# A change to a kernel

A Trainium2 kernel in raw Bass. Each change is traced through the code before it is run; then its result is given, and at the end why.

## The inputs

From the reference program:

~~~python
kernel_name = 'mk_adaln_d1_jaxref_r8_610ca8'
~~~

The reference program's inputs, by name, type and shape:

~~~text
L0_attn_hidden_states: float32 [1, 1024, 512]
L0_attn_scales_q: float32 [4, 4096]
L0_attn_scales_k: float32 [4, 1024]
L0_attn_scales_v: float32 [4, 1024]
L0_attn_scales_o: float32 [32, 512]
L0_attn_qw_q: int32 [512, 4096]
L0_attn_qw_k: int32 [512, 1024]
L0_attn_qw_v: int32 [512, 1024]
L0_attn_qw_o: int32 [4096, 512]
L0_ffn_W_gate: float16 [1792, 512]
L0_ffn_W_up: float16 [1792, 512]
L0_ffn_W_down: float16 [512, 1792]
L0_c: float32 [1, 512]
L0_wmod: float32 [512, 3072]
~~~

## The kernel

This version passes the check below. Parts that the changes do not touch are left out, as marked.

~~~python
from contextlib import ExitStack
import concourse.bass as bass
from concourse import mybir
ALU = mybir.AluOpType
ACT = mybir.ActivationFunctionType
AX = mybir.AxisListType
F32 = mybir.dt.float32
F32R = mybir.dt.float32r
BF16 = mybir.dt.bfloat16
F16 = mybir.dt.float16
I32 = mybir.dt.int32
P = 128
S, H = 1024, 512
NH, NKV, HD = 32, 8, 128
HPG = NH // NKV
M = 1792
KT = H // P
ST = S // P
QB = 512
NB = S // QB
TPB = QB // P
UNITS = NB * HPG
TILES = UNITS * TPB
JOBS = 2 + 2 * HPG
JWK, JWV, JWQ, JWO = 0, 1, 2, 2 + HPG
SCALE = float(HD) ** -0.5
EPS = 1e-5
# ... lines 28 to 30 left out
def f32(ap):
    return ap.bitcast(F32)
class Allocator:
    def __init__(self, nc, ctx):
# ... lines 35 to 148 stand in the diff
        sbuf, psum, sem = al.sbuf, al.psum, al.sem
# ... lines 150 to 159 stand in the diff
        w_full = sbuf("w_full", [P, 2, H])
        qT_hi, qT_lo = sbuf("qT_hi", [P, 2, QB], F32R), sbuf("qT_lo", [P, 2, QB], F32R)
        swapped, roped = sbuf("swapped", [P, QB]), sbuf("roped", [P, QB])
        cosed, sined = sbuf("cosed", [P, QB]), sbuf("sined", [P, QB])
# ... lines 164 to 179 stand in the diff
        k_proj, k_swapped, k_cos, k_sin, k_roped, k_hi_done, k_lo_done = (
            sem(n) for n in ("k_proj", "k_swapped", "k_cos", "k_sin", "k_roped", "k_hi_done", "k_lo_done"))
        v_proj, v_copied, v_turned, v_hi_done, v_lo_done = (
            sem(n) for n in ("v_proj", "v_copied", "v_turned", "v_hi_done", "v_lo_done"))
        q_proj, q_swapped, q_cos, q_sin, q_roped, q_hi_done, q_lo_done = (
            sem(n) for n in ("q_proj", "q_swapped", "q_cos", "q_sin", "q_roped", "q_hi_done", "q_lo_done"))
        scores_ready, max_ready, probs_ready = sem("scores_ready"), sem("max_ready"), sem("probs_ready")
        turn_ready, turn_hi, turn_lo = sem("turn_ready"), sem("turn_hi"), sem("turn_lo")
        recip_ready, r_stored, r_loaded = sem("recip_ready"), sem("r_stored"), sem("r_loaded")
        ctx_ready, ctx_scaled, ctx_hi_done, ctx_lo_done = (
            sem(n) for n in ("ctx_ready", "ctx_scaled", "ctx_hi_done", "ctx_lo_done"))
        out_ready, out_added = sem("out_ready"), sem("out_added")
        block = ctx.enter_context(nc.Block())
# ... lines 193 to 201 left out
        AHEAD = JWO
# ... lines 203 to 246 left out
        KEYS, VALUES = [ps[:, 0, :], ps[:, 1, :]], [ps[:, 2, :], ps[:, 3, :]]
        VTURN = ps[:, 4:6, :].rearrange("p a n -> p (a n)")
        @block.sync
        def _(sp):
            def load_job(g, k, slot):
                sp.dma_start(w_int[:, slot, :], wjobs[g, k]).then_inc(w_loaded[slot], 16)
                sp.dma_start(w_scale[:, slot, :], sjobs[g, k].partition_broadcast(P)).then_inc(w_loaded[slot], 16)
            def spread_recip(g, u, loads):
                sp.wait_ge(recip_ready, g * UNITS + u + 1)
                sp.dma_start(r_scratch[u % 2].rearrange("(t p) -> p t", p=P), row_recip[:, u % 2, :],
                             allow_slow_non_contiguous=True).then_inc(r_stored, 16)
                for job in loads:
# ... lines 259 to 265 stand in the diff
                if k == 1:
                    sp.dma_start(cosT[:, :], cos_dram).then_inc(tables_loaded, 16)
                    sp.dma_start(sinT[:, :], sin_dram).then_inc(tables_loaded, 16)
            for g, k, number, slot in all_jobs(0, False)[:2]:
                sp.wait_ge(w_dequant, number - 1)
                load_job(g, k, slot)
            def body(g, first, last):
                jobs = [(x[0], x[1]) for x in all_jobs(g, last)[2:]]
                if not last:
                    jobs += [(g + 1, JWO), (g + 1, JWO + 1)]
                for u in range(UNITS):
# ... lines 277 to 289 stand in the diff
                pool.tensor_tensor(lo, w_full[:, slot, :], f32(hi), ALU.subtract).then_inc(w_lo_done, 1)
            def q_add(unit):
                pool.wait_ge(q_sin, unit + 1)
                pool.tensor_tensor(roped[:, :], cosed[:, :], sined[:, :], ALU.add).then_inc(q_roped, 1)
            def ctx_lo_part(g, u):
# ... lines 295 to 301 stand in the diff
                for u in range(UNITS):
                    if not (last and u == UNITS - 1):
# ... lines 304 to 317 left out
        def _(act):
            def w_hi(number, k, slot):
                act.wait_ge(w_dequant, number + 1)
                act.copy(w_parts(k)[0], w_full[:, slot, :]).then_inc(w_hi_done, 1)
# ... lines 322 to 339 left out
            def k_swap(g, half):
                act.wait_ge(k_proj, g * NB + half + 1)
                if half:
                    act.wait_ge(k_sin, g * NB + half)
                swap_halves(KEYS[half]).then_inc(k_swapped, 1)
            def k_hi(g, half):
                act.wait_ge(k_roped, g * NB + half + 1)
                act.copy(kT_hi[:, half * QB:(half + 1) * QB], roped_k[:, half, :]).then_inc(k_hi_done, 1)
            def v_copy(g, half):
                act.wait_ge(v_proj, g * NB + half + 1)
                act.copy(vT[:, half * QB:(half + 1) * QB], VALUES[half]).then_inc(v_copied, 1)
# ... lines 351 to 357 stand in the diff
            k_swap(0, 1)
            k_hi(0, 1)
            v_copy(0, 0)
            v_copy(0, 1)
            q_swap(0, CTX)
            v_hi_part(0)
            q_hi(0, 0)
            def body(g, first, last):
                for n in range(TILES):
# ... lines 367 to 375 left out
                    if 2 <= t < 2 + len(jobs):
                        _, k, number, slot = jobs[t - 2]
# ... lines 378 to 403 left out
        def _(dve):
            def dequant(g, k, number, slot, count):
                dve.wait_ge(w_loaded[slot], count * 32)
                if not (isinstance(number, int) and number < 2):
                    dve.wait_ge(w_lo_done, number - 1)
                dve.scalar_tensor_tensor(out=w_full[:, slot, :], in0=w_int[:, slot, :], scalar=-ZERO,
                                         in1=w_scale[:, slot, :], op0=ALU.add, op1=ALU.mult).then_inc(w_dequant, 1)
# ... lines 411 to 443 left out
            def turn(g, n):
                for c, j0, nj in chunks_of(n):
                    hi, lo = turned_parts(n, j0, nj)
                    dve.wait_ge(turn_hi, g * CHUNKS + c + 1)
                    dve.tensor_tensor(lo, chunk(c % 2, nj), f32(hi), ALU.subtract).then_inc(turn_lo, 1)
            def recip(g, u):
                dve.wait_ge(probs_ready, g * TILES + (u + 1) * TPB)
                dve.reciprocal(row_recip[:, u % 2, :], row_sum[:, u % 2, :]).then_inc(recip_ready, 1)
            def ctx_scale(g, u):
                dve.wait_ge(ctx_ready, g * UNITS + u + 1)
                dve.wait_ge(r_loaded, (g * UNITS + u + 1) * 16)
                dve.wait_ge(ctx_lo_done, g * UNITS + u + 1)
                dve.tensor_tensor(ctx_full[:, :], CTX, r_spread[:, u % 2, :], ALU.mult).then_inc(ctx_scaled, 1)
# ... lines 457 to 471 stand in the diff
                pending = None
                for n in range(TILES):
                    u, t = n // TPB, n % TPB
                    width = (u // HPG * TPB + t + 1) * P
                    more = not (last and u == UNITS - 1)
# ... lines 477 to 485 left out
                    if t == 0 and more:
                        q_rope(g * UNITS + u + 1, (u + 1) % UNITS, PROJ)
                    if t == 2 and more:
                        q_lo_part(g * UNITS + u + 1, u + 1)
                    jobs = jobs_in(g, u, last)
                    if 1 <= t < 1 + len(jobs):
                        gj, k, number, slot = jobs[t - 1]
                        before = sum(len(x) for x in JOBS_IN[:u]) + t - 1
# ... lines 494 to 499 stand in the diff
                if not last:
                    k_rope(g + 1, 0)
                turn(g, TILES - 2)
                if not last:
                    k_rope(g + 1, 1)
                    k_lo_part(g + 1, 0)
# ... lines 506 to 511 stand in the diff
                else:
                    for i in range(TPB):
                        out_add(NKV * ST - TPB + i, TPB + i, ps[:, i, :])
            over_groups(dve, body)
        @block.tensor
        def _(pe):
            def projected(out, w_hi, w_lo, b, tiles=range(KT)):
                c = slice(b * QB, (b + 1) * QB)
                for kt in tiles:
                    pe.matmul(out, w_hi[:, kt, :], hT_hi[:, kt, c], start=(kt == 0), stop=False)
                    pe.matmul(out, w_hi[:, kt, :], hT_lo[:, kt, c], start=False, stop=False)
                    mm = pe.matmul(out, w_lo[:, kt, :], hT_hi[:, kt, c], start=False, stop=(kt == KT - 1))
                return mm
# ... lines 525 to 553 left out
            def times_v(g, u, side):
# ... lines 555 to 563 left out
                for j in range(tiles):
# ... lines 565 to 567 left out
                    mm = pe.matmul(CTX[:, c], v_lo[:, j, :], pT_hi[:, at, c], start=False, stop=(j == tiles - 1))
                if side == 1:
                    mm.then_inc(ctx_ready, 1)
            def project_out(tt, out):
                q = slice(tt * P, (tt + 1) * P)
                for h in range(HPG):
                    pe.matmul(out, ctx_hi[:, h, q], wo_hi[h][:, :], start=(h == 0), stop=False)
                    pe.matmul(out, ctx_hi[:, h, q], wo_lo[h][:, :], start=False, stop=False)
                    mm = pe.matmul(out, ctx_lo[:, h, q], wo_hi[h][:, :], start=False, stop=(h == HPG - 1))
                mm.then_inc(out_ready, 1)
            def keys(g):
                for half in range(NB):
                    projected(KEYS[half], wk_hi, wk_lo, half).then_inc(k_proj, 1)
            def values(g, half):
                if half == 0 and not (isinstance(g, int) and g == 0):
                    pe.wait_ge(probs_ready, g * TILES)
                projected(VALUES[half], wv_hi, wv_lo, half).then_inc(v_proj, 1)
            def turn_values(g):
                pe.wait_ge(v_copied, (g + 1) * NB)
# ... lines 587 to 595 stand in the diff
            pe.wait_ge(w_lo_done, 3)
            projected(CTX, wq_hi[0], wq_lo[0], 0).then_inc(q_proj, 1)
            pe.wait_ge(w_lo_done, 4)
# ... lines 599 to 604 stand in the diff
                    u, t = n // TPB, n % TPB
                    if n + 1 < TILES:
                        scores(g, n + 1)
                    elif not last:
                        pe.wait_ge(probs_ready, g * TILES + n)
                        keys(g + 1)
# ... lines 611 to 623 left out
                    if quarters:
                        w = (u + 2) % UNITS
                        if quarters[0] == 0:
# ... lines 627 to 630 left out
                            if u + 2 >= UNITS:
                                k = JWQ + w % HPG
                                number = [x[2] for x in all_jobs(g, last) if x[1] == k][0]
                                pe.wait_ge(w_lo_done, number + 1)
                        mm = projected(PROJ, wq_hi[w % HPG], wq_lo[w % HPG], w // HPG, quarters)
                        if quarters[-1] == KT - 1:
                            mm.then_inc(q_proj, 1)
                    if n:
                        turn(g, n - 1)
# ... lines 640 to 645 stand in the diff
                times_v(g, UNITS - 1, 1)
                if not last:
# ... lines 648 to 650 left out
                else:
                    pe.wait_ge(ctx_lo_done, 1 + NKV * UNITS)
# ... lines 653 to 723 stand in the diff
        mid_hi = [sbuf(f"ffn_mid_hi{s}", [P, QB], F32R) for s in range(2)]
# ... lines 725 to 731 stand in the diff
        block = ctx.enter_context(nc.Block())
        PAIRS = MT // 2
        def over_steps(eng, body, first=0, after=None):
            for b in range(NB):
# ... lines 736 to 738 left out
                with eng.Fori(first, PAIRS - 1) as i:
# ... lines 740 to 743 left out
                if after is not None:
# ... lines 745 to 752 stand in the diff
                        return
                    i_next = 0
                else:
                    i_next = i + 1
# ... lines 757 to 767 stand in the diff
                m = b * MT + i * 2 + s
                act.wait_ge(gate_up, m + 1)
                act.activation(gated[:, s, :], ps[:, 2 * s, :], ACT.Silu).then_inc(silued, 1)
                act.wait_ge(product, m + 1)
                act.copy(mid_hi[s][:, :], mid[:, s, :]).then_inc(hi_done, 1)
            over_steps(act, body)
        @block.vector
        def _(dve):
            def cast_gu(count, s):
                dve.wait_ge(loaded[s], count * 16)
                dve.tensor_copy(w_gu[s][:, :, :].rearrange("p a n -> p (a n)"), raw[:, s, 0:2 * H]).then_inc(gu_cast, 1)
            def cast_down(s):
                dve.tensor_copy(w_down[s][:, :], raw[:, s, 2 * H:3 * H]).then_inc(down_cast, 1)
            def body(b, i, s):
                m = b * MT + i * 2 + s
                end = isinstance(i, int) and i == PAIRS - 1 and b == NB - 1
                dve.wait_ge(silued, m + 1)
                dve.tensor_tensor(mid[:, s, :], gated[:, s, :], ps[:, 2 * s + 1, :], ALU.mult).then_inc(product, 1)
                if not end:
                    cast_gu(b * PAIRS + i + 2, s)
                if not (end and s == 1):
                    if not (isinstance(m, int) and m == 0):
                        dve.wait_ge(down, m)
                    cast_down(1 - s)
                dve.wait_ge(hi_done, m + 1)
                dve.tensor_tensor(mid_lo[s][:, :], mid[:, s, :], f32(mid_hi[s][:, :]), ALU.subtract).then_inc(lo_done, 1)
            def after(b):
                dve.wait_ge(down, (b + 1) * MT)
                for t in range(TPB):
                    i = b * TPB + t
                    dve.tensor_tensor(fin[:, t, :], ps[:, 4 + t, :], gate, ALU.mult).then_inc(scaled, 1)
                    dve.wait_ge(scaled, i + 1)
                    dve.tensor_tensor(x[:, i, :], x[:, i, :], fin[:, t, :], ALU.add).then_inc(added, 1)
            cast_gu(1, 0)
            cast_gu(1, 1)
            cast_down(0)
            over_steps(dve, body, first=1, after=after)
        @block.tensor
        def _(pe):
# ... lines 807 to 819 left out
            def project_down(m, s, first=False, last=False):
                pe.wait_ge(lo_done, m + 1)
                for t in range(TPB):
                    q = slice(t * P, (t + 1) * P)
                    pe.matmul(ps[:, 4 + t, :], mid_hi[s][:, q], w_down[s][:, :], start=first, stop=False)
                    mm = pe.matmul(ps[:, 4 + t, :], mid_lo[s][:, q], w_down[s][:, :], start=False, stop=last)
# ... lines 826 to 838 left out
def build(nc, x, wmod, c, wjobs, sjobs, ffn, cos, sin, ident_dram, masks_dram, r_scratch, out):
    ctx = ExitStack()
    with ctx:
        al = Allocator(nc, ctx)
        hT_hi, hT_lo = al.sbuf("hT_hi", [P, KT, S], F32R), al.sbuf("hT_lo", [P, KT, S], F32R)
# ... lines 844 to 863 stand in the diff
    import numpy as np
    import concourse.bacc as bacc
    from concourse.bass_utils import run_bass_kernel_spmd
    def by_head(w, heads):
        return w.reshape(-1, P, heads, HD).transpose(2, 1, 0, 3).reshape(heads, P, -1)
# ... lines 869 to 875 left out
    wjobs = jobs(by_head(array(L0_attn_qw_k), NKV), by_head(array(L0_attn_qw_v), NKV),
                 by_head(array(L0_attn_qw_q), NH), array(L0_attn_qw_o).reshape(NH, HD, H))
    sjobs = jobs(scale_by_head(array(L0_attn_scales_k), NKV), scale_by_head(array(L0_attn_scales_v), NKV),
# ... lines 879 to 881 left out
    ffn = np.ascontiguousarray(np.concatenate(
# ... lines 883 to 886 left out
    cos = np.ascontiguousarray(np.concatenate([np.cos(angle), np.cos(angle)], axis=1).T.astype(np.float32))
    sin = np.ascontiguousarray(np.concatenate([-np.sin(angle), np.sin(angle)], axis=1).T.astype(np.float32))
    bf16 = mybir.dt.np(BF16)
    masks = np.zeros((P, 2, P), bf16)
# ... lines 891 to 897 left out
    r_scratch = nc.dram_tensor("r_scratch", (2, QB), F32, kind="Internal").ap()
# ... lines 899 to 903 left out
~~~

## The check

Each version is built for the chip and then run in the instruction-level simulator with its race detector on. The run must end, and the outputs must be finite and agree with the reference within bounds. A version can fail by a data race, a semaphore race, a deadlock, NaN or inf, wrong values, a read of memory that it has not written, or a refusal by the build. The simulator fills memory that was never written with NaN and refuses most reads of bytes that still belong to an earlier tile. The race detector takes semaphore waits and drains, with what follows from them, as order. Queue order serves between TensorE's matmuls and transposes, except in the row-tile case below; on another engine it does not order a compute instruction's write after an earlier compute instruction's read, whatever the distance. It also counts as data races, when nothing orders them, two engines on one PSUM bank and 32-partition quadrant, reads included; two matmuls from different row tiles of one tiling mode into one bank and quadrant; and two Pool instructions in which different Q7 cores both read or both write the same 16 partitions, the cores being counted from each operand's start partition. A wait on an engine's compute instruction covers its earlier compute instructions. Most reads of SBUF or PSUM bytes last written under another tensor's name are refused, padding included.

## Change 1, to the kernel above

~~~diff
--- before.py
+++ after.py
@@ -35,114 +35,88 @@
         self.nc, self.ctx = nc, ctx
     def sbuf(self, name, shape, dt=F32):
         return self.ctx.enter_context(self.nc.sbuf_tensor(name, shape, dt))
+    def sbuf_shared(self, name, shape, shared_shape=None):
+        with self.nc.sbuf_tensor(name + "_place", shared_shape or shape, F32) as place:
+            pass
+        return self.sbuf(name, shape, F32R), place
     def psum(self, name, shape, dt=F32):
         return self.ctx.enter_context(self.nc.psum_tensor(name, shape, dt))
     def sem(self, name):
         return self.ctx.enter_context(self.nc.semaphore(name))
-def normalise_phase(nc, tag, x_dram, x_sb, wmod_dram, c_dram, ident, hT_hi, hT_lo):
-    ctx = ExitStack()
-    with ctx:
-        al = Allocator(nc, ctx)
-        sbuf, psum, sem = al.sbuf, al.psum, (lambda n: al.sem(tag + n))
-        wmod = sbuf(tag + "wmod", [P, KT, 2 * H])
-        c_col, c_silu = sbuf(tag + "c_col", [P, KT]), sbuf(tag + "c_silu", [P, KT])
-        mod, scale1 = sbuf(tag + "mod", [P, 2 * KT]), sbuf(tag + "scale1", [P, KT])
-        x = x_sb if x_sb is not None else sbuf(tag + "x", [P, ST, H])
-        stats, mv = sbuf(tag + "stats", [P, ST, 6]), sbuf(tag + "mv", [P, ST, 2])
-        std, rstd = sbuf(tag + "std", [P, ST]), sbuf(tag + "rstd", [P, ST])
-        xn = sbuf(tag + "xn", [P, ST, H])
-        z = sbuf(tag + "z", [P, 2, QB])
-        ps_mod, ps_t = psum(tag + "ps_mod", [P, 512]), psum(tag + "ps_t", [P, 2, 512])
-        mod_loaded, silu_done, mod_ready, mod_copied = (sem(n) for n in ("mod_loaded", "silu_done", "mod_ready",
-                                                                         "mod_copied"))
-        x_loaded = [sem(f"x_loaded{b}") for b in range(NB)]
-        stats_done, aggr_done, var_done, std_done, rstd_done, xn_done = (
-            sem(n) for n in ("stats_done", "aggr_done", "var_done", "std_done", "rstd_done", "xn_done"))
-        turned, modulated, hi_done, lo_done = (sem(n) for n in ("turned", "modulated", "hi_done", "lo_done"))
-        block = ctx.enter_context(nc.Block())
-        @block.sync
-        def _(sp):
-            if x_sb is None:
-                for b in range(NB):
-                    sp.dma_start(x[:, b * TPB:(b + 1) * TPB, :],
-                                 x_dram[b * QB:(b + 1) * QB, :].rearrange("(t p) n -> p t n", p=P))\
-                        .then_inc(x_loaded[b], 16)
-        @block.gpsimd
-        def _(pool):
-            pool.dma_start(c_col[:, :], c_dram).then_inc(mod_loaded, 16)
-            pool.dma_start(wmod[:, :, :], wmod_dram.rearrange("(t p) n -> p t n", p=P)).then_inc(mod_loaded, 16)
-        @block.vector
-        def _(dve):
-            for b in range(NB):
-                tiles = range(b * TPB, (b + 1) * TPB)
-                if x_sb is None:
-                    dve.wait_ge(x_loaded[b], 16)
-                for i in tiles:
-                    dve.bn_stats(stats[:, i, :], x[:, i, :]).then_inc(stats_done, 1)
-                for i in tiles:
-                    dve.wait_ge(stats_done, i + 1)
-                    dve.bn_aggr(mv[:, i, :], stats[:, i, :]).then_inc(aggr_done, 1)
-                half = slice(b * TPB, (b + 1) * TPB)
-                dve.wait_ge(aggr_done, (b + 1) * TPB)
-                dve.tensor_scalar(std[:, half], mv[:, half, 1], EPS, None, ALU.add).then_inc(var_done, 1)
-                dve.wait_ge(std_done, b + 1)
-                dve.reciprocal(rstd[:, half], std[:, half]).then_inc(rstd_done, 1)
-                dve.wait_ge(rstd_done, b + 1)
-                for i in tiles:
-                    dve.tensor_scalar(xn[:, i, :], x[:, i, :], mv[:, i, 0:1], rstd[:, i:i + 1],
-                                      ALU.subtract, ALU.mult).then_inc(xn_done, 1)
-            dve.wait_ge(mod_ready, 1)
-            dve.tensor_copy(mod[:, :], ps_mod[:, 0:2 * KT]).then_inc(mod_copied, 1)
-            dve.tensor_scalar(scale1[:, :], ps_mod[:, KT:2 * KT], 1.0, None, ALU.add).then_inc(mod_copied, 1)
-            for n in range(NB * KT):
-                b, kt = n // KT, n % KT
-                c = slice(b * QB, (b + 1) * QB)
-                dve.wait_ge(hi_done, n + 1)
-                dve.tensor_tensor(hT_lo[:, kt, c], z[:, n % 2, :], f32(hT_hi[:, kt, c]),
-                                  ALU.subtract).then_inc(lo_done, 1)
-        @block.scalar
-        def _(act):
-            for b in range(NB):
-                half = slice(b * TPB, (b + 1) * TPB)
-                act.wait_ge(var_done, b + 1)
-                act.activation(std[:, half], std[:, half], ACT.Sqrt).then_inc(std_done, 1)
-            act.wait_ge(mod_loaded, 32)
-            act.activation(c_silu[:, :], c_col[:, :], ACT.Silu).then_inc(silu_done, 1)
-            act.wait_ge(mod_copied, 2)
-            for n in range(NB * KT):
-                b, kt = n // KT, n % KT
-                act.wait_ge(turned, n + 1)
-                if n >= 2:
-                    act.wait_ge(lo_done, n - 1)
-                act.activation(z[:, n % 2, :], ps_t[:, n % 2, :], ACT.Identity, bias=mod[:, kt:kt + 1],
-                               scale=scale1[:, kt:kt + 1]).then_inc(modulated, 1)
-                act.wait_ge(modulated, n + 1)
-                act.copy(hT_hi[:, kt, b * QB:(b + 1) * QB], z[:, n % 2, :]).then_inc(hi_done, 1)
-        @block.tensor
-        def _(pe):
-            pe.wait_ge(silu_done, 1)
-            for j in range(2 * KT):
-                for kt in range(KT):
-                    mm = pe.matmul(ps_mod[:, j:j + 1], wmod[:, kt, j * P:(j + 1) * P], c_silu[:, kt:kt + 1],
-                                   start=(kt == 0), stop=(kt == KT - 1))
-            mm.then_inc(mod_ready, 1)
-            for n in range(NB * KT):
-                b, kt = n // KT, n % KT
-                if kt == 0:
-                    pe.wait_ge(xn_done, (b + 1) * TPB)
-                if n >= 2:
-                    pe.wait_ge(modulated, n - 1)
-                for t in range(TPB):
-                    mm = pe.transpose(ps_t[:, n % 2, t * P:(t + 1) * P], xn[:, b * TPB + t, kt * P:(kt + 1) * P],
-                                      ident[:, :])
-                mm.then_inc(turned, 1)
+class Normalise:
+    def __init__(self, nc, al, tag, x, xn, z, banks, shift, scale1, ident, hT_hi, hT_lo):
+        self.nc, self.x, self.xn, self.z, self.banks, self.shift, self.scale1 = nc, x, xn, z, banks, shift, scale1
+        self.ident, self.hT_hi, self.hT_lo = ident, hT_hi, hT_lo
+        self.stats, self.mv = al.sbuf(tag + "stats", [P, ST, 6]), al.sbuf(tag + "mv", [P, ST, 2])
+        self.var, self.std = al.sbuf(tag + "var", [P, ST]), al.sbuf(tag + "std", [P, ST])
+        self.rstd, self.fix = al.sbuf(tag + "rstd", [P, ST]), al.sbuf(tag + "fix", [P, ST])
+        (self.stats_done, self.aggr_done, self.var_done, self.std_done, self.rstd_done, self.xn_done, self.turned,
+         self.modulated, self.hi_done, self.lo_done) = (
+            al.sem(tag + n) for n in ("stats_done", "aggr_done", "var_done", "std_done", "rstd_done", "xn_done",
+                                      "turned", "modulated", "hi_done", "lo_done"))
+    def tokens_dve(self, dve, b):
+        x, mv, var, std, rstd, fix = self.x, self.mv, self.var, self.std, self.rstd, self.fix
+        tiles, half = range(b * TPB, (b + 1) * TPB), slice(b * TPB, (b + 1) * TPB)
+        for i in tiles:
+            dve.bn_stats(self.stats[:, i, :], x[:, i, :]).then_inc(self.stats_done, 1)
+        for i in tiles:
+            dve.wait_ge(self.stats_done, i + 1)
+            dve.bn_aggr(mv[:, i, :], self.stats[:, i, :]).then_inc(self.aggr_done, 1)
+        dve.wait_ge(self.aggr_done, (b + 1) * TPB)
+        dve.tensor_scalar(var[:, half], mv[:, half, 1], EPS, None, ALU.add).then_inc(self.var_done, 1)
+        step = 5 * b
+        dve.wait_ge(self.std_done, b + 1)
+        dve.reciprocal(rstd[:, half], std[:, half]).then_inc(self.rstd_done, 1)
+        dve.wait_ge(self.rstd_done, step + 1)
+        dve.tensor_tensor(fix[:, half], rstd[:, half], rstd[:, half], ALU.mult).then_inc(self.rstd_done, 1)
+        dve.wait_ge(self.rstd_done, step + 2)
+        dve.tensor_tensor(fix[:, half], fix[:, half], var[:, half], ALU.mult).then_inc(self.rstd_done, 1)
+        dve.wait_ge(self.rstd_done, step + 3)
+        dve.tensor_scalar(fix[:, half], fix[:, half], -0.5, 1.5, ALU.mult, ALU.add).then_inc(self.rstd_done, 1)
+        dve.wait_ge(self.rstd_done, step + 4)
+        dve.tensor_tensor(rstd[:, half], rstd[:, half], fix[:, half], ALU.mult).then_inc(self.rstd_done, 1)
+        dve.wait_ge(self.rstd_done, step + 5)
+        for i in tiles:
+            dve.tensor_scalar(self.xn[:, i, :], x[:, i, :], mv[:, i, 0:1], rstd[:, i:i + 1],
+                              ALU.subtract, ALU.mult).then_inc(self.xn_done, 1)
+    def root_act(self, act, b):
+        half = slice(b * TPB, (b + 1) * TPB)
+        act.wait_ge(self.var_done, b + 1)
+        act.activation(self.std[:, half], self.var[:, half], ACT.Sqrt).then_inc(self.std_done, 1)
+    def piece_pe(self, pe, n):
+        b, kt = n // KT, n % KT
+        if kt == 0:
+            pe.wait_ge(self.xn_done, (b + 1) * TPB)
+        if n >= 2:
+            pe.wait_ge(self.modulated, n - 1)
+        for t in range(TPB):
+            mm = pe.transpose(self.banks[n % 2][:, t * P:(t + 1) * P],
+                              self.xn[:, b * TPB + t, kt * P:(kt + 1) * P], self.ident[:, :])
+        mm.then_inc(self.turned, 1)
+    def piece_act(self, act, n):
+        b, kt = n // KT, n % KT
+        act.wait_ge(self.turned, n + 1)
+        if n >= 2:
+            act.wait_ge(self.lo_done, n - 1)
+        act.activation(self.z[:, n % 2, :], self.banks[n % 2], ACT.Identity, bias=self.shift[:, kt:kt + 1],
+                       scale=self.scale1[:, kt:kt + 1]).then_inc(self.modulated, 1)
+        act.wait_ge(self.modulated, n + 1)
+        act.copy(self.hT_hi[:, kt, b * QB:(b + 1) * QB], self.z[:, n % 2, :]).then_inc(self.hi_done, 1)
+    def piece_lo(self, eng, n):
+        b, kt = n // KT, n % KT
+        c = slice(b * QB, (b + 1) * QB)
+        eng.wait_ge(self.hi_done, n + 1)
+        eng.tensor_tensor(self.hT_lo[:, kt, c], self.z[:, n % 2, :], f32(self.hT_hi[:, kt, c]),
+                          ALU.subtract).then_inc(self.lo_done, 1)
 def chunks_of(n):
     b, t = n // (HPG * TPB), n % TPB
     first = n if b == 0 else HPG * TPB + 2 * (n - HPG * TPB)
     width = b * TPB + t + 1
     return [(first + k, TPB * k, min(TPB, width - TPB * k)) for k in range(b + 1)]
 CHUNKS = HPG * TPB * 3
-def attention_phase(nc, hT_hi, hT_lo, acc, ident, identb, maskb, wjobs, sjobs, cos_dram, sin_dram, r_scratch):
+def attention_phase(nc, hT_hi, hT_lo, acc, ident, masks, pT_hi, pT_lo, x, mod_cols, x_again, x_dram, wmod_dram, c_dram,
+                    wjobs, sjobs, cos_dram, sin_dram, ident_dram, masks_dram, r_scratch):
+    identb, maskb = masks[:, 0, :], masks[:, 1, :]
     ctx = ExitStack()
     with ctx:
         al = Allocator(nc, ctx)
@@ -150,10 +124,11 @@
         cosT, sinT = sbuf("cosT", [P, S]), sbuf("sinT", [P, S])
         kT_hi, kT_lo = sbuf("kT_hi", [P, S], F32R), sbuf("kT_lo", [P, S], F32R)
         v_hi, v_lo = sbuf("v_hi", [P, ST, HD], F32R), sbuf("v_lo", [P, ST, HD], F32R)
-        wk_hi, wk_lo = sbuf("wk_hi", [P, KT, HD], F32R), sbuf("wk_lo", [P, KT, HD], F32R)
-        wv_hi, wv_lo = sbuf("wv_hi", [P, KT, HD], F32R), sbuf("wv_lo", [P, KT, HD], F32R)
-        wq_hi = [sbuf(f"wq_hi{h}", [P, KT, HD], F32R) for h in range(HPG)]
-        wq_lo = [sbuf(f"wq_lo{h}", [P, KT, HD], F32R) for h in range(HPG)]
+        kv_parts = [al.sbuf_shared(n, [P, KT, HD], [P, H]) for n in ("wk_hi", "wk_lo", "wv_hi", "wv_lo")]
+        q_parts = [[al.sbuf_shared(f"wq_{n}{h}", [P, KT, HD], [P, H]) for n in ("hi", "lo")] for h in range(HPG)]
+        (wk_hi, wk_lo, wv_hi, wv_lo), kv_places = [x[0] for x in kv_parts], [x[1] for x in kv_parts]
+        wq_hi, wq_lo = [x[0][0] for x in q_parts], [x[1][0] for x in q_parts]
+        q_places = [[part[1] for x in q_parts[h:h + 2] for part in x] for h in (0, 2)]
         wo_hi = [sbuf(f"wo_hi{h}", [P, H], F32R) for h in range(HPG)]
         wo_lo = [sbuf(f"wo_lo{h}", [P, H], F32R) for h in range(HPG)]
         w_int, w_scale = sbuf("w_int", [P, 2, H], I32), sbuf("w_scale", [P, 2, H])
@@ -164,16 +139,33 @@
         probs = sbuf("probs", [P, 2, S])
         vT = probs[:, 0, :]
         roped_k = sbuf("roped_k", [P, NB, QB])
-        pT_hi, pT_lo = sbuf("pT_hi", [P, ST, QB], F32R), sbuf("pT_lo", [P, ST, QB], F32R)
-        ctx_hi, ctx_lo = sbuf("ctx_hi", [P, HPG, QB], F32R), sbuf("ctx_lo", [P, HPG, QB], F32R)
+        (ctx_hi, w_shift), (ctx_lo, w_scale1) = (al.sbuf_shared(n, [P, HPG, QB]) for n in ("ctx_hi", "ctx_lo"))
         ctx_full = sbuf("ctx_full", [P, QB])
         r_spread = sbuf("r_spread", [P, 2, QB])
         neg_max = sbuf("neg_max", [P, 2])
+        mod_sign, mod_mag = sbuf("mod_sign", [P, 2 * KT]), sbuf("mod_mag", [P, 2 * KT])
         row_sum = sbuf("row_sum", [P, 2, TPB])
         row_recip = sbuf("row_recip", [P, 2, TPB])
         ps = psum("ps", [P, 8, 512])
         SCORES = [ps[:, 0:2, :].rearrange("p a n -> p (a n)"), ps[:, 2:4, :].rearrange("p a n -> p (a n)")]
         TURN, CTX, PROJ = [ps[:, 4, :], ps[:, 5, :]], ps[:, 6, :], ps[:, 7, :]
+        xn = acc
+        z = probs[:, 0, :].rearrange("p (a n) -> p a n", n=QB)
+        mod1_rows = probs[:, 1, :].rearrange("p (a n) -> p a n", n=H)
+        c_col, c_silu, ones = sbuf("c_col", [P, KT]), sbuf("c_silu", [P, KT]), sbuf("ones", [P, 1])
+        mod1 = sbuf("mod1", [P, 2 * KT])
+        norm = Normalise(nc, al, "n1_", x, xn, z, TURN, mod1[:, 0:KT], mod1[:, KT:2 * KT], ident, hT_hi, hT_lo)
+        MOD2 = [(2, kv_places, roped_k[:, 0, :]),
+                (5, kv_places, roped_k[:, 1, :]),
+                (3, q_places[0], w_scale[:, 0, :]),
+                (4, q_places[1], w_scale[:, 1, :])]
+        MOD2_LOAD, MOD2_SUM = (0, 3, 4, 5), (2, 4, 6, 7)
+        c_loaded, consts_loaded, wmod_loaded = sem("c_loaded"), sem("consts_loaded"), sem("wmod_loaded")
+        x_loaded = [sem(f"x_loaded{b}") for b in range(NB)]
+        silu_done, ones_ready = sem("silu_done"), sem("ones_ready")
+        mod1_sums, mod1_ready, mod1_copied = sem("mod1_sums"), sem("mod1_ready"), sem("mod1_copied")
+        mod2_loaded, mod2_sums, mod2_ready, mod2_steps = (
+            sem(n) for n in ("mod2_loaded", "mod2_sums", "mod2_ready", "mod2_steps"))
         tables_loaded = sem("tables_loaded")
         w_loaded = [sem("w_loaded0"), sem("w_loaded1")]
         w_dequant, w_hi_done, w_lo_done = sem("w_dequant"), sem("w_hi_done"), sem("w_lo_done")
@@ -259,7 +251,24 @@
                     load_job(*job)
                 sp.wait_ge(r_stored, (g * UNITS + u + 1) * 16)
                 sp.dma_start(r_spread[:, u % 2, :], r_scratch[u % 2].partition_broadcast(P)).then_inc(r_loaded, 16)
-            for k in range(AHEAD):
+            def load_x(b, loaded):
+                sp.dma_start(x[:, b * TPB:(b + 1) * TPB, :],
+                             x_dram[b * QB:(b + 1) * QB, :].rearrange("(t p) n -> p t n", p=P)).then_inc(loaded[b], 16)
+            def load_mod2(j):
+                col, places, _ = MOD2[j]
+                for kt in range(KT):
+                    sp.dma_start(places[kt][:, :], wmod_dram[kt * P:(kt + 1) * P, col * H:(col + 1) * H])\
+                        .then_inc(mod2_loaded, 16)
+            sp.dma_start(c_col[:, :], c_dram).then_inc(c_loaded, 16)
+            load_x(0, x_loaded)
+            for j, w in enumerate((w_shift, w_scale1)):
+                sp.dma_start(w[:, :, :], wmod_dram[:, j * H:(j + 1) * H].rearrange("(t p) n -> p t n", p=P))\
+                    .then_inc(wmod_loaded, 16)
+            sp.dma_start(ident[:, :], ident_dram).then_inc(consts_loaded, 16)
+            load_job(0, 0, 0)
+            load_x(1, x_loaded)
+            sp.dma_start(masks[:, :, :], masks_dram).then_inc(consts_loaded, 16)
+            for k in range(1, AHEAD):
                 if k >= 2:
                     sp.wait_ge(w_dequant, k - 1)
                 load_job(0, k, k % 2)
@@ -277,13 +286,23 @@
                     done = jobs_in(g, u, last)
                     loads = [(*jobs.pop(0), x[3]) for x in done if jobs]
                     spread_recip(g, u, loads)
+                    if last and u in MOD2_LOAD:
+                        j = MOD2_LOAD.index(u)
+                        if j == 0:
+                            sp.wait_ge(v_proj, NKV * NB)
+                        elif j == 1:
+                            sp.wait_ge(mod2_sums, KT)
+                        else:
+                            sp.wait_ge(q_proj, g * UNITS + u + 2)
+                        load_mod2(j)
+                if last:
+                    sp.wait_ge(ctx_ready, NKV * UNITS)
+                    for b in range(NB):
+                        load_x(b, x_again)
             over_groups(sp, body)
         @block.gpsimd
         def _(pool):
-            pool.memset(f32(pT_hi[:, 5, 0:P]), 0.0)
-            pool.memset(f32(pT_lo[:, 5, 0:P]), 0.0)
-            pool.memset(f32(pT_hi[:, 7, 2 * P:3 * P]), 0.0)
-            pool.memset(f32(pT_lo[:, 7, 2 * P:3 * P]), 0.0).then_inc(ctx_lo_done, 1)
+            pool.memset(ones[:, :], 1.0).then_inc(ones_ready, 1)
             def w_lo(number, k, slot):
                 hi, lo = w_parts(k)
                 pool.wait_ge(w_hi_done, number + 1)
@@ -295,7 +314,18 @@
                 pool.wait_ge(ctx_hi_done, g * UNITS + u + 1)
                 pool.tensor_tensor(ctx_lo[:, u % HPG, :], ctx_full[:, :], f32(ctx_hi[:, u % HPG, :]),
                                    ALU.subtract).then_inc(ctx_lo_done, 1)
-            for k in range(AHEAD):
+            w_lo(0, 0, 0)
+            for n in range(KT):
+                norm.piece_lo(pool, n)
+            w_lo(1, 1, 1)
+            for n in range(KT, NB * KT):
+                norm.piece_lo(pool, n)
+            pool.memset(acc[:, :, :], 0.0).then_inc(out_added, 1)
+            pool.memset(f32(pT_hi[:, 5, 0:P]), 0.0)
+            pool.memset(f32(pT_lo[:, 5, 0:P]), 0.0)
+            pool.memset(f32(pT_hi[:, 7, 2 * P:3 * P]), 0.0)
+            pool.memset(f32(pT_lo[:, 7, 2 * P:3 * P]), 0.0).then_inc(ctx_lo_done, 1)
+            for k in range(2, AHEAD):
                 w_lo(k, k, k % 2)
             q_add(0)
             def body(g, first, last):
@@ -351,7 +381,18 @@
             def v_hi_part(g):
                 act.wait_ge(v_turned, g + 1)
                 act.copy(v_hi[:, :, :].rearrange("p t d -> p (t d)"), VTURN).then_inc(v_hi_done, 1)
-            for k in range(AHEAD):
+            act.wait_ge(c_loaded, 16)
+            act.activation(c_silu[:, :], c_col[:, :], ACT.Silu).then_inc(silu_done, 1)
+            norm.root_act(act, 0)
+            w_hi(0, 0, 0)
+            norm.root_act(act, 1)
+            act.wait_ge(mod1_copied, 2)
+            for n in range(KT):
+                norm.piece_act(act, n)
+            w_hi(1, 1, 1)
+            for n in range(KT, NB * KT):
+                norm.piece_act(act, n)
+            for k in range(2, AHEAD):
                 w_hi(k, k, k % 2)
             k_swap(0, 0)
             k_hi(0, 0)
@@ -457,15 +498,53 @@
             def out_add(number, tile, src):
                 dve.wait_ge(out_ready, number + 1)
                 dve.tensor_tensor(acc[:, tile, :], src, acc[:, tile, :], ALU.add).then_inc(out_added, 1)
-            dve.memset(acc[:, :, :], 0.0).then_inc(out_added, 1)
-            dve.wait_ge(out_added, 1)
-            for k in range(AHEAD):
+            def weigh(rows, kt, total, sums, count):
+                if kt == 0:
+                    dve.tensor_scalar(total, rows, c_silu[:, kt:kt + 1], None, ALU.mult).then_inc(sums, 1)
+                else:
+                    dve.wait_ge(sums, count)
+                    dve.scalar_tensor_tensor(out=total, in0=rows, scalar=c_silu[:, kt:kt + 1], in1=total,
+                                             op0=ALU.mult, op1=ALU.add).then_inc(sums, 1)
+            def mod2_sum(j, kt):
+                _, places, total = MOD2[j]
+                dve.wait_ge(mod2_loaded, 16 * (j + 1) * KT)
+                weigh(places[kt][:, :], kt, total, mod2_sums, j * KT + kt)
+            def mod2_columns():
+                gates, rest = slice(0, 2 * KT), slice(2 * KT, 3 * KT)
+                dve.wait_ge(mod2_ready, 1)
+                dve.tensor_scalar(mod_sign[:, :], PROJ[:, gates], 0.0, 2.0, ALU.is_ge, ALU.mult).then_inc(mod2_steps, 1)
+                dve.tensor_scalar(mod_mag[:, :], PROJ[:, gates], -1.0, None, ALU.mult).then_inc(mod2_steps, 1)
+                dve.tensor_copy(mod_cols[:, rest], PROJ[:, rest]).then_inc(mod2_steps, 1)
+                dve.tensor_scalar(mod_cols[:, 3 * KT:4 * KT], PROJ[:, 3 * KT:4 * KT], 1.0, None,
+                                  ALU.add).then_inc(mod2_steps, 1)
+                dve.wait_ge(mod2_steps, 4)
+                dve.tensor_tensor(mod_mag[:, :], mod_mag[:, :], PROJ[:, gates], ALU.max).then_inc(mod2_steps, 1)
+                dve.wait_ge(mod2_steps, 5)
+                dve.tensor_scalar(mod_mag[:, :], mod_mag[:, :], 0.25, None, ALU.max).then_inc(mod2_steps, 1)
+                dve.wait_ge(mod2_steps, 6)
+                dve.scalar_tensor_tensor(out=mod_cols[:, gates], in0=mod_sign[:, :], scalar=-1.0, in1=mod_mag[:, :],
+                                         op0=ALU.add, op1=ALU.mult).then_inc(mod2_steps, 1)
+            dve.wait_ge(x_loaded[0], 16)
+            norm.tokens_dve(dve, 0)
+            dequant(0, 0, 0, 0, 1)
+            dve.wait_ge(silu_done, 1)
+            dve.wait_ge(wmod_loaded, 32)
+            for kt in range(KT):
+                for j, w in enumerate((w_shift, w_scale1)):
+                    weigh(w[:, kt, :], kt, mod1_rows[:, j, :], mod1_sums, 2 * kt + j - 1)
+            dve.wait_ge(mod1_ready, 1)
+            dve.tensor_copy(mod1[:, 0:KT], CTX[:, 0:KT]).then_inc(mod1_copied, 1)
+            dve.tensor_scalar(mod1[:, KT:2 * KT], CTX[:, KT:2 * KT], 1.0, None, ALU.add).then_inc(mod1_copied, 1)
+            dve.wait_ge(x_loaded[1], 16)
+            norm.tokens_dve(dve, 1)
+            for k in range(1, AHEAD):
                 dequant(0, k, k, k % 2, k // 2 + 1)
             dve.wait_ge(tables_loaded, 32)
             for half in range(NB):
                 k_rope(0, half)
                 k_lo_part(0, half)
             q_rope(0, 0, CTX, first=True)
+            dve.wait_ge(out_added, 1)
             v_lo_part(0)
             q_lo_part(0, 0)
             def body(g, first, last):
@@ -494,6 +573,8 @@
                         dequant(gj, k, number, slot, AHEAD // 2 + g * (JOBS // 2) + before // 2 + 1)
                     if t == 3 and u:
                         ctx_scale(g, u - 1)
+                    if last and u in MOD2_SUM:
+                        mod2_sum(MOD2_SUM.index(u), t)
                     if n >= 2:
                         turn(g, n - 2)
                 recip(g, UNITS - 1)
@@ -506,6 +587,8 @@
                 turn(g, TILES - 1)
                 if not last:
                     k_lo_part(g + 1, 1)
+                if last:
+                    mod2_columns()
                 ctx_scale(g, UNITS - 1)
                 if not last:
                     v_lo_part(g + 1)
@@ -587,9 +670,25 @@
                 for j in range(ST):
                     mm = pe.transpose(VTURN[:, j * P:(j + 1) * P], vT[:, j * P:(j + 1) * P], ident[:, :])
                 mm.then_inc(v_turned, 1)
-            pe.wait_ge(ctx_lo_done, 1)
+            def mod_columns(out, sums, ready):
+                for j, rows in enumerate(sums):
+                    for kt in range(KT):
+                        mm = pe.matmul(out[:, j * KT + kt:j * KT + kt + 1], rows[:, kt * P:(kt + 1) * P], ones[:, :],
+                                       start=True, stop=True)
+                mm.then_inc(ready, 1)
+            pe.wait_ge(ones_ready, 1)
+            pe.wait_ge(mod1_sums, 2 * KT)
+            mod_columns(CTX, [mod1_rows[:, j, :] for j in range(2)], mod1_ready)
+            pe.wait_ge(consts_loaded, 32)
+            for n in range(KT + 2):
+                norm.piece_pe(pe, n)
             pe.wait_ge(w_lo_done, 1)
-            keys(0)
+            pe.wait_ge(norm.lo_done, KT)
+            projected(KEYS[0], wk_hi, wk_lo, 0).then_inc(k_proj, 1)
+            for n in range(KT + 2, NB * KT):
+                norm.piece_pe(pe, n)
+            pe.wait_ge(norm.lo_done, NB * KT)
+            projected(KEYS[1], wk_hi, wk_lo, 1).then_inc(k_proj, 1)
             pe.wait_ge(w_lo_done, 2)
             values(0, 0)
             values(0, 1)
@@ -599,6 +698,7 @@
             projected(PROJ, wq_hi[1], wq_lo[1], 0).then_inc(q_proj, 1)
             turn_values(0)
             pe.wait_ge(w_lo_done, AHEAD)
+            pe.wait_ge(ctx_lo_done, 1)
             scores(0, 0)
             def body(g, first, last):
                 for n in range(TILES):
@@ -640,6 +740,10 @@
                 if not last:
                     values(g + 1, 0)
                 turn(g, TILES - 1)
+                if last:
+                    pe.wait_ge(mod2_sums, len(MOD2) * KT)
+                    pe.wait_ge(out_added, 1 + g * ST + TPB)
+                    mod_columns(PROJ, [total for _, _, total in MOD2], mod2_ready)
                 times_v(g, UNITS - 1, 0)
                 if not last:
                     values(g + 1, 1)
@@ -653,71 +757,62 @@
                     for i in range(TPB):
                         project_out(i, ps[:, i, :])
             over_groups(pe, body)
-def residual_phase(nc, tag, acc, gate, x_dram):
+def residual_phase(nc, acc, x, x_loaded, mod_cols, gates, ident, hT_hi, hT_lo, raw, raw_loaded, ffn_dram):
     ctx = ExitStack()
     with ctx:
         al = Allocator(nc, ctx)
-        xin = al.sbuf(tag + "xin", [P, ST, H])
-        x_loaded, scaled, added = al.sem(tag + "x_loaded"), al.sem(tag + "scaled"), al.sem(tag + "added")
+        xn, z = al.sbuf("n2_xn", [P, ST, H]), al.sbuf("n2_z", [P, 2, QB])
+        ps = al.psum("n2_ps", [P, 4, 512])
+        norm = Normalise(nc, al, "n2_", acc, xn, z, [ps[:, 0, :], ps[:, 1, :]], mod_cols[:, 2 * KT:3 * KT],
+                         mod_cols[:, 3 * KT:4 * KT], ident, hT_hi, hT_lo)
+        gate_ready, gate_copied, scaled, added = (al.sem(n) for n in ("gate_ready", "gate_copied", "r_scaled", "r_added"))
         block = ctx.enter_context(nc.Block())
         @block.sync
         def _(sp):
-            sp.dma_start(xin[:, :, :], x_dram.rearrange("(t p) n -> p t n", p=P)).then_inc(x_loaded, 16)
+            for s in range(2):
+                sp.dma_start(raw[:, s, :], ffn_dram[s]).then_inc(raw_loaded[s], 16)
+        @block.tensor
+        def _(pe):
+            for j in range(2):
+                for kt in range(KT):
+                    col = mod_cols[:, j * KT + kt:j * KT + kt + 1]
+                    mm = pe.matmul(ps[:, 2 + j, kt * P:(kt + 1) * P], col.to_broadcast([P, P]), ident[:, :],
+                                   start=True, stop=True)
+                mm.then_inc(gate_ready, 1)
+            for n in range(NB * KT):
+                norm.piece_pe(pe, n)
+        @block.scalar
+        def _(act):
+            for j in range(2):
+                act.wait_ge(gate_ready, j + 1)
+                act.copy(gates[:, j, :], ps[:, 2 + j, :]).then_inc(gate_copied, 1)
+            norm.root_act(act, 0)
+            for n in range(KT):
+                norm.piece_act(act, n)
+            norm.root_act(act, 1)
+            for n in range(KT, NB * KT):
+                norm.piece_act(act, n)
         @block.vector
         def _(dve):
-            for i in range(ST):
-                dve.tensor_tensor(acc[:, i, :], acc[:, i, :], gate, ALU.mult).then_inc(scaled, 1)
-                if i == 0:
-                    dve.wait_ge(x_loaded, 16)
-                dve.wait_ge(scaled, i + 1)
-                dve.tensor_tensor(acc[:, i, :], acc[:, i, :], xin[:, i, :], ALU.add).then_inc(added, 1)
-            dve.wait_ge(added, ST)
-def gate_phase(nc, gates, wga_dram, wgb_dram, c_dram):
-    ctx = ExitStack()
-    with ctx:
-        al = Allocator(nc, ctx)
-        wgate = al.sbuf("g_w", [P, KT, 2 * H])
-        c_col, c_silu = al.sbuf("g_c", [P, KT]), al.sbuf("g_silu", [P, KT])
-        sign, mag = al.sbuf("g_sign", [P, 2, H]), al.sbuf("g_mag", [P, 2, H])
-        ps_g = al.psum("g_ps", [P, 2, 512])
-        loaded, silu_done, ready, step = (al.sem("g_" + n) for n in ("loaded", "silu_done", "ready", "step"))
-        block = ctx.enter_context(nc.Block())
-        @block.sync
-        def _(sp):
-            sp.dma_start(c_col[:, :], c_dram).then_inc(loaded, 16)
-            for i, w in enumerate((wga_dram, wgb_dram)):
-                sp.dma_start(wgate[:, :, i * H:(i + 1) * H], w.rearrange("(t p) n -> p t n", p=P)).then_inc(loaded, 16)
-        @block.scalar
-        def _(act):
-            act.wait_ge(loaded, 48)
-            act.activation(c_silu[:, :], c_col[:, :], ACT.Silu).then_inc(silu_done, 1)
-        @block.tensor
-        def _(pe):
-            pe.wait_ge(silu_done, 1)
-            for i in range(2):
-                for kt in range(KT):
-                    mm = pe.matmul(ps_g[:, i, :], c_silu[:, kt:kt + 1].to_broadcast([P, P]),
-                                   wgate[:, kt, i * H:(i + 1) * H], start=(kt == 0), stop=(kt == KT - 1))
-            mm.then_inc(ready, 1)
-        @block.vector
-        def _(dve):
-            dve.wait_ge(ready, 1)
-            dve.tensor_scalar(sign[:, :, :], ps_g[:, :, :], 0.0, 2.0, ALU.is_ge, ALU.mult).then_inc(step, 1)
-            dve.tensor_scalar(mag[:, :, :], ps_g[:, :, :], -1.0, None, ALU.mult).then_inc(step, 1)
-            dve.wait_ge(step, 2)
-            dve.tensor_tensor(mag[:, :, :], mag[:, :, :], ps_g[:, :, :], ALU.max).then_inc(step, 1)
-            dve.wait_ge(step, 3)
-            dve.tensor_scalar(mag[:, :, :], mag[:, :, :], 0.25, None, ALU.max).then_inc(step, 1)
-            dve.wait_ge(step, 4)
-            dve.scalar_tensor_tensor(out=gates[:, :, :], in0=sign[:, :, :], scalar=-1.0, in1=mag[:, :, :],
-                                     op0=ALU.add, op1=ALU.mult).then_inc(step, 1)
-            dve.wait_ge(step, 5)
-def ffn_phase(nc, hT_hi, hT_lo, x, gate, ffn_dram, out_dram):
+            dve.wait_ge(gate_copied, 1)
+            for b in range(NB):
+                for i in range(b * TPB, (b + 1) * TPB):
+                    dve.tensor_tensor(acc[:, i, :], acc[:, i, :], gates[:, 0, :], ALU.mult).then_inc(scaled, 1)
+                dve.wait_ge(x_loaded[b], 16)
+                for i in range(b * TPB, (b + 1) * TPB):
+                    dve.wait_ge(scaled, i + 1)
+                    dve.tensor_tensor(acc[:, i, :], acc[:, i, :], x[:, i, :], ALU.add).then_inc(added, 1)
+                dve.wait_ge(added, (b + 1) * TPB)
+                norm.tokens_dve(dve, b)
+        @block.gpsimd
+        def _(pool):
+            for n in range(NB * KT):
+                norm.piece_lo(pool, n)
+def ffn_phase(nc, hT_hi, hT_lo, x, gate, raw, loaded, ffn_dram, out_dram):
     ctx = ExitStack()
     with ctx:
         al = Allocator(nc, ctx)
         sbuf, psum, sem = al.sbuf, al.psum, (lambda n: al.sem("ffn_" + n))
-        raw = sbuf("ffn_raw", [P, 2, 3 * H], F16)
         w_gu = [sbuf(f"ffn_w_gu{s}", [P, 2 * KT, P], F32R) for s in range(2)]
         w_down = [sbuf(f"ffn_w_down{s}", [P, H], F32R) for s in range(2)]
         gated, mid = sbuf("ffn_gated", [P, 2, QB]), sbuf("ffn_mid", [P, 2, QB])
@@ -725,7 +820,6 @@
         mid_lo = [sbuf(f"ffn_mid_lo{s}", [P, QB], F32R) for s in range(2)]
         fin = sbuf("ffn_fin", [P, TPB, H])
         ps = psum("ffn_ps", [P, 8, 512])
-        loaded = [sem("loaded0"), sem("loaded1")]
         gu_cast, down_cast, gate_up, silued, product, hi_done, lo_done, down = (
             sem(n) for n in ("gu_cast", "down_cast", "gate_up", "silued", "product", "hi_done", "lo_done", "down"))
         scaled, added, stored = sem("scaled"), sem("added"), sem("stored")
@@ -745,8 +839,6 @@
                     after(b)
         @block.sync
         def _(sp):
-            for s in range(2):
-                sp.dma_start(raw[:, s, :], ffn_dram[s]).then_inc(loaded[s], 16)
             def body(b, i, s):
                 if isinstance(i, int):
                     if b == NB - 1:
@@ -757,11 +849,10 @@
                 sp.wait_ge(down_cast, b * MT + i * 2 + s + 1)
                 sp.dma_start(raw[:, s, :], ffn_dram[i_next * 2 + s]).then_inc(loaded[s], 16)
             over_steps(sp, body)
-            for b in range(NB):
-                sp.wait_ge(added, (b + 1) * TPB)
-                sp.dma_start(out_dram[b * QB:(b + 1) * QB, :].rearrange("(t p) n -> p t n", p=P),
-                             x[:, b * TPB:(b + 1) * TPB, :]).then_inc(stored, 16)
-            sp.wait_ge(stored, 16 * NB)
+            for i in range(ST):
+                sp.wait_ge(added, i + 1)
+                sp.dma_start(out_dram[i * P:(i + 1) * P, :], x[:, i, :]).then_inc(stored, 16)
+            sp.wait_ge(stored, 16 * ST)
         @block.scalar
         def _(act):
             def body(b, i, s):
@@ -844,20 +935,17 @@
         acc = al.sbuf("acc", [P, ST, H])
         ident = al.sbuf("ident", [P, P])
         masks = al.sbuf("masks", [P, 2, P], BF16)
-        consts_loaded = al.sem("consts_loaded")
-        with nc.Block() as block:
-            @block.sync
-            def _(sp):
-                sp.dma_start(ident[:, :], ident_dram).then_inc(consts_loaded, 16)
-                sp.dma_start(masks[:, :, :], masks_dram).then_inc(consts_loaded, 16)
-                sp.wait_ge(consts_loaded, 32)
-        normalise_phase(nc, "n1_", x, None, wmod[:, 0:2 * H], c, ident, hT_hi, hT_lo)
-        attention_phase(nc, hT_hi, hT_lo, acc, ident, masks[:, 0, :], masks[:, 1, :], wjobs, sjobs, cos, sin, r_scratch)
+        mod_cols = al.sbuf("mod_cols", [P, 4 * KT])
+        (pT_hi, x_place), pT_lo = al.sbuf_shared("pT_hi", [P, ST, QB]), al.sbuf("pT_lo", [P, ST, QB], F32R)
+        x_again = [al.sem(f"x_again{b}") for b in range(NB)]
+        attention_phase(nc, hT_hi, hT_lo, acc, ident, masks, pT_hi, pT_lo, x_place, mod_cols, x_again, x, wmod, c,
+                        wjobs, sjobs, cos, sin, ident_dram, masks_dram, r_scratch)
         gates = al.sbuf("gates", [P, 2, H])
-        gate_phase(nc, gates, wmod[:, 2 * H:3 * H], wmod[:, 5 * H:6 * H], c)
-        residual_phase(nc, "r1_", acc, gates[:, 0, :], x)
-        normalise_phase(nc, "n2_", None, acc, wmod[:, 3 * H:5 * H], c, ident, hT_hi, hT_lo)
-        ffn_phase(nc, hT_hi, hT_lo, acc, gates[:, 1, :], ffn, out)
+        raw = al.sbuf("raw", [P, 2, 3 * H], F16)
+        raw_loaded = [al.sem("raw_loaded0"), al.sem("raw_loaded1")]
+        residual_phase(nc, acc, x_place, x_again, mod_cols, gates, ident, hT_hi, hT_lo,
+                       raw, raw_loaded, ffn)
+        ffn_phase(nc, hT_hi, hT_lo, acc, gates[:, 1, :], raw, raw_loaded, ffn, out)
 def kernel(L0_attn_hidden_states, L0_attn_scales_q, L0_attn_scales_k, L0_attn_scales_v, L0_attn_scales_o,
            L0_attn_qw_q, L0_attn_qw_k, L0_attn_qw_v, L0_attn_qw_o, L0_ffn_W_gate, L0_ffn_W_up, L0_ffn_W_down,
            L0_c, L0_wmod):
~~~

### Trace

1. The diff, hunk by hunk.
- Helpers: `sbuf_shared` opens a "_place" tensor, frees it, and opens the F32R tensor in its room. `Normalise` replaces the norm phase, with new semaphores.
- Attention buffers: wk, wv, wq, ctx and pT get places; `xn = acc`; `z` and `mod1_rows` lie in `probs`; MOD2 tables; one semaphore `mod2_loaded`.
- SP: input loads, `load_mod2` at u in (0, 3, 4, 5) of the last group, then x again.
- Pool, ACT: norm pieces between weight casts; `acc` memset on Pool.
- DVE: `weigh`, `mod2_sum` at u in (2, 4, 6, 7), `mod2_columns`.
- PE: `mod_columns` into CTX (bank 6) and PROJ (bank 7); transposes into banks 4 and 5.
- Residual phase: gate rows, second norm, `raw` prefetch. FFN: stores per tile. `build`: new order.

2. Space in attention, bytes per partition. hT 32768, acc 16384, ident and masks 1024, pT 32768 make 82944. cos/sin 8192, kT 8192, v 8192, wk/wv 8192, wq 16384, wo 16384 bring 148480. w_int, w_scale, w_full 12288, qT 8192, the four rope tiles 8192, probs 8192, roped_k 4096 bring 189440. ctx parts 16384, ctx_full 2048, r_spread 4096 bring 211968. Small ones: mod_cols 64, neg_max 8, sums 64, mod_sign/mag 64, c_col, c_silu, ones and mod1 68, stats 192, mv 64, four vectors 128: 652. The total of 212620 lies under about 212,800, and rounding the smallest up to 32 B adds 84. It fits.

3. Start-up, can it stall? DVE runs `tokens_dve(0)`, `dequant(0)`, the weighing, then `tokens_dve(1)`. ACT runs root 0, `w_hi(0)`, root 1, then `mod1_copied`. Root 1 needs `var_done` 2, given after `mod1_ready`, which needs PE, Pool's `ones_ready` 1 and `mod1_sums` 8. PE pieces 0 to 5: piece 4 needs `xn_done` 8, piece 5 needs `modulated` 4. Pool's `w_lo(1)` follows pieces 0 to 3 and needs ACT's `w_hi(1)` after `dequant(1)`, which follows tokens 1. `dequant(3)` needs `w_lo_done` 2, reached. No cycle.

4. Is x overwritten while read? The Pool memset of pT_hi follows `piece_lo(7)`, through hi_done, turned and `xn_done` 8, so every x read is over. The acc memset has the same chain, and the PE transposes are behind `turned`. DVE waits `out_added` 1 before the body. `vT` over `z`: PE waits `norm.lo_done` 8 before the value projection. Closed.

5. Weighing: at kt=1, j=0 the count is 1, at kt=1, j=1 it is 2, at kt=3, j=1 it is 6; each names the earlier write of that total. PE sums rows against `ones`, giving column kt of the modulation. CTX is reused only after `w_lo_done` 3, behind DVE's copy. Correct.

6. `load_mod2(0)` waits `v_proj` 16, the last use of wk and wv; `load_mod2(1)` waits `mod2_sums` 4. Totals in roped_k and w_scale are written after their readers in the last group. Reads go through the place names, as the DMA writes do. Closed.

7. When do loads and sums meet? SP in unit u first passes `sp.wait_ge(recip_ready, g * UNITS + u + 1)`. The in-loop call of `recip` stands in left-out lines 477-485. `recip(g,u)` waits `probs_ready` for tile u*4+3, and the last one stands just after the loop, so it comes at the earliest late in unit u and more naturally in unit u+1. For u=3 the load of j=1 is needed by `mod2_sum(1, 0)` at u=4, t=0. With recip at t=0 ahead of that sum it works. With recip at t=1, DVE waits `mod2_loaded` 128 while SP waits for a `recip` queued behind it: a deadlock. So the t=0 placement is the natural one that lets the kernel run.

8. With t=0, does `mod2_loaded` stay unambiguous? j=2 is issued after `recip(g,4)`; its sum at u=6 does `dve.wait_ge(mod2_loaded, 16 * (j + 1) * KT)` = 192. j=3 is issued at SP u=5, after `recip(g,5)`, which DVE issues at u=6, t=0, before that wait. Between the two loads SP waits `recip_ready`, `r_stored` and `q_proj`, none a completion of j=2. Four DMAs of j=2 (128 to 192) and four of j=3 (192 to 256) can be in flight together. The Trainium skill's DMA page says completion is not FIFO per issuing engine, and that two in-flight DMAs sharing one semaphore let the wait pass early. The value 192 can be met by j=3's increments with a row block of j=2 missing. For j=1 this does not arise: j=2 is issued after `recip(g,4)`, behind the 128 wait. For j=3 the wait of 256 is the whole sum.

9. Second question at the same load: are the wq3 parts free? `q_proj` is 2 before the body and u+3 after unit u. The last use of wq3 is w=7, computed in unit 5, count g*8+8. SP waits `q_proj, g * UNITS + u + 2` = g*8+7 at u=5, which covers w=6 only. For j=2 at u=4 the value g*8+6 covers w=5, correct. At u=5 order must come from `recip(g,5)`: DVE knows at most that scores of tile 24 are done, and PE issues those before the projection quarters of n=23. If a quarter falls at t=3, the DMA writes `wq_hi3`'s bytes unordered with the PE read. The quarters' placing is left out, so this stays possible.

10. A recip at t=3 of unit u itself would close both 8 (j=3 would still be issued before the wait, so it closes only the deadlock) and not 9. So the 192 wait is exposed there too. Only t≥1 of unit u+1 protects it, and that placement deadlocks at step 7.

11. The rest: PROJ is waited for by `out_added, 1 + g * ST + TPB`; `mod2_steps` 4, 5, 6 order the gate steps; the x reload waits `ctx_ready` 64, after all pT_hi reads. In the residual phase `gate_ready` rises per j, and banks 2 and 3 differ from pieces' 0 and 1. Stores wait `added` i+1. All close.

12. Weighing: the shared `mod2_loaded` with j=2 and j=3 in flight fails in every placement of `recip` that avoids the deadlock. The wq3 overwrite is a possible companion, and a deadlock is the alternative if `recip` sits later. The forecast is a semaphore race at the 192 wait.

Verdict before the run: it fails with a semaphore race (chance of passing: 22 in 100).

### Result

The version failed with a data race.

~~~text
RaceCondition: Single-core race (core 0)
WRITE(wq_hi3_place) without proper synchronization with prior op READ(wq_hi3) which is PE instruction #6180, but this WRITE is only synchronized with PE instructions through #6171. The current op is SDMA packets on HWDGE queue of SP (qSPDynamicHW) engines 0,1,2,3,4,5,6,7,8,9,10,11,12,13,14,15 (#307 on engine 0).
Prior Instruction I-5844 :  PE Matmult out=[dt.float32@ps_set+3584:[[4096, 128], [1, 512]]] in=[dt.float32r@hT_lo_set+512:[[4096, 128], [1, 512]], dt.float32r@wq_hi3_set:[[512, 128], [1, 128]]] start_tensor_calc=False stop_tensor_calc=False tile_size=(128, 128) tile_position=(0, 0) 
Current Instruction I-360 :  SP DMACopy out=[dt.float32@wq_hi3_place_set:[[512, 128], [1, 512]]] in=[dt.float32@in_wmod_set+788480:[[3072, 128], [1, 512]]] queue=qSPDynamicHW mode=Copy oob_is_err=True cce_op=AluOpType.bypass single_packet=False ant_dge_precooked=True  update:S[mod2_loaded]+=16
~~~

## Why change 1 failed

Another version passed the same check. Against the failing version:

~~~diff
--- before.py
+++ after.py
@@ -293,7 +293,7 @@
                         elif j == 1:
                             sp.wait_ge(mod2_sums, KT)
                         else:
-                            sp.wait_ge(q_proj, g * UNITS + u + 2)
+                            sp.wait_ge(q_proj, g * UNITS + HPG + 2 * (j - 1))
                         load_mod2(j)
                 if last:
                     sp.wait_ge(ctx_ready, NKV * UNITS)
~~~

The last-group load with j=3 is issued at u=5, and `sp.wait_ge(q_proj, g * UNITS + u + 2)` asks for g*8+7. Two q projections stand before the loop, and unit u adds w=`(u + 2) % UNITS`. Count g*8+7 is therefore w=6, while w=7, the last user of wq3, raises it to g*8+8.

`MOD2[3]` uses `q_places[1]`: wq_hi2, wq_lo2, wq_hi3, wq_lo3. The DMA's source offset 788480 = 256*3072 + 4*512, so it is kt=2, into `wq_hi3_place`. The prior read takes `wq_hi3` and `hT_lo` from column 512 into `ps+3584`, bank 7. That is `projected(PROJ, ...)` for w=7, kt=0. The SP's waits covered PE only through #6171, and the read is #6180.

The repair's `g * UNITS + HPG + 2 * (j - 1)` gives g*8+6 for j=2, unchanged, and g*8+8 for j=3. The `.then_inc(q_proj, 1)` on w=7's last matmul then precedes the write. The Trainium skill's TensorE page says matmuls complete in program order, so this is a cure. The deciding rule is in the message: a DMA's write needs a wait that covers PE's earlier read. A chip has no such order either, so modulation weights could replace wq3 while w=7 still reads it (not run).

The trace in hindsight. Step 9 had the fault, with the right count: "g*8+7 at u=5, which covers w=6 only". It was left as possible because the quarters' placing is left out. Step 12 then ranked it below the semaphore race of step 8. The printed counts already showed that the wait written to guard wq3 was one short, which deserved first place.

Step 8 assumed that the checker objects to j=2 and j=3 sharing `mod2_loaded`. The passing version keeps that semaphore and the wait for 192, and its new value adds no wait for j=2's completion. The check accepted it, so the forecast of a semaphore race had no support there. Step 8 also passed over what the `r_stored` wait covers. At u=5 the `r_scratch` store is issued after j=2's loads, and SP waits for its full count before it issues j=3. The Trainium skill's DMA page says that a semaphore increment lands only after every earlier write from its SDMA engine. By its rule for the engine count, the store, with 128 partitions outermost, uses all 16 engines. On that account j=2 has landed before j=3 starts, so the two are not in flight together (not run on a chip).

Step 10 contradicts itself: it says an earlier `recip` "would close both 8", then that it closes only the deadlock.

To carry over. When a load reuses weight buffers behind a projection counter, count the increments up to the last reader of every buffer in that load, including those made before the loop. A wait that comes out one short of that reader should rank above a hazard inferred from DMA completion order.
